# adaLN-modulated Mamba selective scan followed by a top-2 mixture of experts

A Trainium2 kernel in raw Bass, and a series of changes to it. Each change is traced through the code, then its result is given.

The scan phase runs eight groups of sixteen states. PE replicates B into PSUM banks 4 and 5, DVE multiplies (gpsimd for the four `SHARED` states) and scans, gpsimd forms the products, and PE sums them in banks 6 and 7. `outward_y` then projects sixteen token tiles, DVE adds them to `x_tok`, and the second norm and the top-2 routing go quarter by quarter through `pick`, `ranks` and `place_of`. gpsimd scatters each routed row of `h2row` into `xs_dram`, counted per quarter in `sent`. SP then loads 128 rows per slot into `xg`, and an entry of `ready` tells whether an expert's first 128 rows already lie in the first three quarters. Every cross-engine order is a hand-written semaphore wait.

## The inputs

The reference program's inputs, by name, type and shape:

~~~text
L0_attn_hidden_states: float32 [2, 1024, 256]
L0_attn_Wx: float32 [128, 256]
L0_attn_bx: float32 [128]
L0_attn_Wz: float32 [512, 256]
L0_attn_bz: float32 [512]
L0_attn_conv_w: float32 [512, 1, 4]
L0_attn_conv_b: float32 [512]
L0_attn_WB: float32 [128, 256]
L0_attn_WC: float32 [512, 256]
L0_attn_Wdt_down: float32 [128, 256]
L0_attn_Wdt: float32 [512, 128]
L0_attn_bdt: float32 [512]
L0_attn_A_log: float32 [512, 16]
L0_attn_D: float32 [512]
L0_attn_Wout: float32 [256, 512]
L0_attn_bout: float32 [256]
L0_ffn_gate_kernel: float32 [256, 8]
L0_ffn_w0_kernel: float32 [8, 256, 512]
L0_ffn_w1_kernel: float32 [8, 256, 512]
L0_ffn_wo_kernel: float32 [8, 512, 256]
L0_c: float32 [2, 256]
L0_wmod: float32 [256, 1536]
~~~

## The kernel

This version passes the check below. Parts that the changes do not touch are left out, as marked.

~~~python
import itertools
from contextlib import ExitStack
import numpy as np
import concourse.bass as bass
from concourse import mybir
F32 = mybir.dt.float32
BF16 = mybir.dt.bfloat16
U32 = mybir.dt.uint32
I32 = mybir.dt.int32
ALU = mybir.AluOpType
ACT = mybir.ActivationFunctionType
AX = mybir.AxisListType
P = 128
NB = 2
L = 1024
DM = 256
DIN = 512
DXB = 128
DS = 16
DC = 4
NE = 8
MLP = 512
T = NB * L
NT = T // P
NTB = L // P
KD = DM // P
CH = DIN // P
HF = 512
BLK = P // DS
NG = NB * CH
GS = NG * DS
HC = P // DS
HB = P // (DIN // DXB) // DS
PARTS = 3
KM = MLP // P
LAG = 4
RC = 4
HR = 4
PR = 2
SHARED = (2, 6, 10, 14)
OWN = DS - len(SHARED)
NS = (2 * T - NE) // P + NE
EPS = 1e-5
XW = DM + 5
BX, CB, BDT, DD, BZ, CW, AL = 0, CH, 2 * CH, 3 * CH, 4 * CH, 5 * CH, 5 * CH + CH * DC
NCOL = AL + DIN // BLK
CI8, CIS, CYW, CTRI = P, P + NE, P + NE + NS, P + NE + NS + 2 * P - BLK
SPAIRS = (NS - 3) // 2
RT = T + P
XR = NE * RT + 8 * P
NQ = 4
TQ = NT // NQ
NX = NS - NE
assert NS % 2 and NS - T * 2 // P <= 8
def adaln_mamba_moe(nc, x, cols, rows, consts, sels, cT, wmod, wx, wz, wB, wC, wdd, wdt, wout, gate, w0, w1, wo, out):
    ctx = ExitStack()
    with ctx:
        def sb(name, shape, dt=F32):
            return ctx.enter_context(nc.sbuf_tensor(name, shape, dt))
        def sem(name):
            return ctx.enter_context(nc.semaphore(name))
        xs_dram = nc.dram_tensor("expert_in_scratch", (XR, XW), F32, kind="Internal").ap()
        rows_dram = nc.dram_tensor("mod_rows_scratch", (NB, 4 * DM), F32, kind="Internal").ap()
        B_dram = nc.dram_tensor("B_parts_scratch", (NG, PARTS, 32, L), BF16, kind="Internal").ap()
        A_dram = nc.dram_tensor("A_scratch", (DIN, DS), F32, kind="Internal").ap()
        C_dram = nc.dram_tensor("C_scratch", (NB * DIN, L), F32, kind="Internal").ap()
        du_dram = nc.dram_tensor("du_scratch", (NG, P, L), F32, kind="Internal").ap()
        PS = ctx.enter_context(nc.psum_tensor("PS", [P, 8, HF], F32))
# ... lines 69 to 106 left out
        Y = sb("Y", [P, NB * CH * L])
        POOL = 2 * NE * KD * MLP + NT * XW
# ... lines 109 to 230 left out
        w01_in, wo_in, sent, xg_in = sem("w01_in"), sem("wo_in"), [sem(f"sent{q}") for q in range(NQ)], [sem("xg_in0"), sem("xg_in1")]
        xT_mm, xT_done, h0_mm, h01_mm, sil_done, inter_done = (sem(n) for n in ("xT_mm", "xT_done", "h0_mm", "h01_mm", "sil_done", "inter_done"))
        iT_mm, iT_done, oe_mm, yo_done = (sem(n) for n in ("iT_mm", "iT_done", "oe_mm", "yo_done"))
        x2_out, noted, meta_done, gsel_done, yo_free, added = (sem(n) for n in ("x2_out", "noted", "meta_done", "gsel_done", "yo_free", "added"))
        col_in = sem("col_in")
        ident_by_in, wdt_in, wz_in, placed_w = (sem(n) for n in ("ident_by_in", "wdt_in", "wz_in", "placed_w"))
        placed, tails_known, ready_known, arrived = sem("placed"), sem("tails_known"), sem("ready_known"), sem("arrived")
        def by_place(rows):
            return rows.rearrange("(h b) n -> b h n", h=HC)
        def owned_to(k):
            return k - shared_to(k)
        def shared_to(k):
            return sum(j < k for j in SHARED)
        def pair(bank):
            return PS[:, bank:bank + 2, :].rearrange("p a n -> p (a n)")
# ... lines 246 to 249 left out
        def _(sp):
            wmod_rows = wmod.rearrange("(k p) n -> p k n", p=P)
            def x_rows(q):
                sp.dma_start(x_tok[:, 4 * q:4 * q + 4, :], x_dram[:, 4 * q:4 * q + 4, :]).then_inc(x_in[q], 16)
            sp.dma_start(wmod_sb[:, :, 0:2 * DM], wmod_rows[:, :, 0:2 * DM]).then_inc(wmod_col_in, 16)
            x_rows(0)
# ... lines 256 to 263 left out
            sp.dma_start(wz_raw, wz.rearrange("(k p) n -> p k n", p=P)).then_inc(wz_in, 16)
            sp.dma_start(gate_sb[:, :, :], gate.rearrange("(k p) n -> p k n", p=P)).then_inc(w_in, 16)
            for c in range(CH):
                sp.dma_start(wout_sb[:, c, :], by_place(wout[P * c:P * c + P, :])).then_inc(w_in, 16)
            sp.wait_ge(acol_turned, 1)
            sp.dma_start(A_dram.rearrange("(n k) s -> n (k s)", k=BLK), aturn).then_inc(acol_out, 16)
# ... lines 270 to 277 left out
            sp.wait_ge(mod_mm, 2)
            sp.dma_start(row, rows).then_inc(w_in, 16)
            sp.wait_ge(mod_step, 10)
            sp.dma_start(rows_dram.rearrange("b (i n) -> b i n", i=4), mod_rows).then_inc(rows_out, 16)
# ... lines 282 to 284 left out
            def C_to_dram(b, c):
                sp.wait_ge(C_copied, b * CH + c + 2)
                sp.dma_start(C_dram[b * DIN + c * P:b * DIN + c * P + P, :], C_st[:, c % 2, :]).then_inc(C_out[c % 2], 16)
            def taps_of(c):
                for k in range(DC):
                    sp.dma_start(taps[P // DC * k:P // DC * (k + 1), c % 2, :],
                                 x_pad[P // CH * c:P // CH * (c + 1), k:k + L]).then_inc(taps_in[c % 2], 16)
            def du_to_dram(g):
                sp.wait_ge(du_made, g + 1)
                sp.dma_start(du_dram[g], du_st[g % 2]).then_inc(du_out[g % 2], 16)
# ... lines 295 to 312 left out
            for landed, n in [(B_out, CH * (1 + NB) - 1)] + [(o, NB * CH // 2) for o in C_out]:
                sp.wait_ge(landed, 16 * (1 + n))
            sp.sem_inc(stk_free, 1)
            sp.wait_ge(zero_rows, 4)
# ... lines 317 to 319 left out
            def B_of(g2, r):
                sp.dma_start(stk[0:PARTS * 32, r, :],
                             B_dram[bass.ds(g2 * 2 + r, 1)].rearrange("g a i n -> (g a i) n")).then_inc(stk_in[r], 16)
            def du_of(g2, r):
                sp.dma_start(du[:, r, :], du_dram[bass.ds(g2 * 2 + r, 1)].rearrange("g p n -> (g p) n")).then_inc(du_in[r], 16)
            def w0_of(e):
                sp.wait_ge(exp_done, DS * (e + 1))
                sp.dma_start(w0_sb[:, e], w0[e].rearrange("(k p) n -> p k n", p=P)).then_inc(w01_in, 16)
            def C_of(g2, last):
                for r in range(2):
                    for k in range(DS):
                        sp.wait_ge(prod_done, g2 * (2 * DS) + (r * DS + k + 1))
                        sp.dma_start(crep[:, k % RC, :],
                                     C_dram.rearrange("(h s) n -> h s n", s=DS)[bass.ds((g2 * 2 + r) * HC, HC), k, :]
                                     .unsqueeze(0).broadcast_to([DS, HC, L])).then_inc(crep_in[k % RC], 16)
                        if last and k in (3, 7, 11):
                            w0_of(3 * r + k // 4)
# ... lines 337 to 339 left out
                        if k == DS // 2 + 2 and not (last and r == 1):
                            sp.wait_ge(scan_done, g2 * (2 * DS) + (r * DS + 2))
                            du_of(g2 + r, 1 - r)
            sp.wait_ge(z_mm, 1)
# ... lines 344 to 350 left out
            C_of(NG // 2 - 1, True)
            sp.wait_ge(ysum_done, RC + NG * DS)
            w0_of(NG - 2)
            w0_of(NG - 1)
# ... lines 355 to 359 left out
            for q in range(NQ):
                tiles = slice(TQ * q, TQ * q + TQ)
                sp.wait_ge(x2_step, TQ * q + TQ)
                sp.dma_start(out_dram[:, tiles, :], x_tok[:, tiles, :]).then_inc(x2_out, 16)
            def rows_in(first, r):
                sp.dma_start(xg[:, r, :], xs_dram[bass.ds(first, P), :]).then_inc(xg_in[r], 16)
            sp.wait_ge(o_mm, NT)
            sp.wait_ge(ready_known, 1)
            sp.sem_inc(arrived, 1)
            for q in range(NQ - 1):
                sp.wait_ge(sent[q], 16 * 2 * TQ)
            for e in range(NE):
                if e >= 2:
                    sp.wait_ge(xT_mm, e - 1)
                    sp.wait_ge(meta_done, 4 * (e - 1))
                needed = sp.value_load(ready[0:1, e:e + 1], min_val=1, max_val=2)
                sp.wait_ge(arrived, needed)
                rows_in(e * RT, e % 2)
            sp.wait_ge(c_over, 1)
            sp.wait_ge(xs_zeroed, 16)
            sp.wait_ge(arrived, 2)
            def row_of(slot):
                return sp.value_load(rtab[0:1, bass.ds(slot, 1)], min_val=0, max_val=XR - P)
            with sp.Fori(NE // 2 - 1, SPAIRS) as s2:
                for r in range(2):
                    first = row_of(s2 * 2 + (r + 2))
                    sp.wait_ge(xT_mm, s2 * 2 + (r + 1))
# ... lines 387 to 393 left out
        def _(pe):
# ... lines 395 to 401 left out
            pe.wait_ge(ident_in, 16)
            pe.wait_ge(col_in, 16 * 2)
            pe.transpose(PS[0:DIN // BLK, 1, 0:P], col[:, AL:NCOL], ident[:, :]).then_inc(acol_mm, 1)
            pe.wait_ge(conv_by_done, 1)
# ... lines 406 to 431 left out
            with pe.Fori(0, NB) as b:
# ... lines 433 to 437 left out
                def h_cols(k, half):
                    return hT[:, k, bass.ds(b * L + half * HF, HF)]
# ... lines 440 to 450 left out
                def dd_of():
                    pe.wait_ge(dt_free, b * CH + 1)
                    project(4, KD, lambda k: wdd_sb[:, k, :], h_cols, six_mm)
                def B_of():
                    pe.wait_ge(C_copied, b * CH + 1)
                    project(6, KD, lambda k: wB_sb[:, k, :], h_cols, six_mm)
# ... lines 457 to 484 left out
                C_of(3)
            pe.wait_ge(w_in, 16 * (2 + CH))
            pe.wait_ge(u_done, 2 + NB * CH)
            pe.wait_ge(placed_w, 2)
            pe.sem_inc(sz_done, 2)
            with pe.Fori(0, NB) as b:
# ... lines 491 to 499 left out
            def front(g2, r, k):
                n = g2 * (2 * DS) + (r * DS + k + 1)
                if k == 0:
                    pe.wait_ge(stk_in[r], g2 * 16 + 16)
                if k - 1 in SHARED:
                    pe.wait_ge(spread_in, g2 * (2 * len(SHARED)) + (r * len(SHARED) + shared_to(k)))
                else:
                    pe.wait_ge(dbu_done, g2 * (2 * OWN) + (r * OWN + owned_to(k) + 1))
                for half in range(2):
                    m = pe.matmul(PS[:, 4 + half, :], sel[0:PARTS * 32, k, :], stk[0:PARTS * 32, r, HF * half:HF * half + HF],
                                  start=True, stop=True)
                m.then_inc(brep_mm, 1)
                if k == DS - 1:
                    pe.wait_ge(brep_mm, n)
                    pe.sem_inc(stk_free, 1)
            def back(g2, r, k):
                if k == 0:
                    pe.wait_ge(yev_done, g2 * 2 + (r + 1))
                    pe.wait_ge(ud_done, g2 * 2 + (r + 1))
                    for half in range(2):
                        pe.matmul(PS[:, 6 + half, :], ident[:, :],
                                  uT[:, bass.ds(g2 * 2 + r, 1), HF * half:HF * half + HF].rearrange("p c n -> p (c n)"),
                                  start=True, stop=False)
                pe.wait_ge(prod_done, g2 * (2 * DS) + (r * DS + k + 1 + RC))
                for half in range(2):
                    m = pe.matmul(PS[:, 6 + half, :], ident[:, :], prod[:, k % PR, HF * half:HF * half + HF],
                                  start=False, stop=k == DS - 1)
                m.then_inc(ysum_done, 1)
            def outward_y(t):
                b, at = t // NTB, t % NTB * P
                if t == 0:
                    pe.wait_ge(folded, 2)
                    pe.wait_ge(gated, CH)
                if t in (0, 2):
                    pe.wait_ge(scan_done, 2 + NG * DS - (t == 0))
                if t == NTB:
                    pe.wait_ge(gated, CH * NB)
                if t >= 4:
                    pe.wait_ge(x2_step, t - 3)
                for k in range(CH):
                    m = pe.matmul(PS[:, t % 4, 0:DM], uT[:, b * CH + k, at:at + P], (wout0, wout_sb)[b][:, k, :],
                                  start=k == 0, stop=k == CH - 1)
                m.then_inc(o_mm, 1)
            def blocks_of(g2, last):
                for r in range(2):
                    for k in range(DS):
                        if k + LAG < DS:
                            front(g2, r, k + LAG)
                        elif r == 0 or not last:
                            front(g2 + r, 1 - r, k + LAG - DS)
                        if last and r == 1 and k == DS - 2:
                            outward_y(0)
                            outward_y(1)
                        elif last and r == 1 and k == DS - 1:
                            outward_y(2)
                        back(g2, r, k)
            for k in range(LAG):
                front(0, 0, k)
            with pe.Fori(0, NG // 2 - 1) as g2:
                blocks_of(g2, False)
            blocks_of(NG // 2 - 1, True)
            def turn_h2(t):
                pe.wait_ge(h2_rows, t + 1)
                if t >= 2:
                    pe.wait_ge(h2_done, t - 1)
                for k in range(KD):
                    m = pe.transpose(PS[:, 4 + t % 2, P * k:P * k + P], h2row[:, t, P * k:P * k + P], ident[:, :])
                m.then_inc(h2_mm, 1)
            def logits(t):
                q, i = t // TQ, t % TQ
                pe.wait_ge(h2_done, t + 1)
                if q >= 2 and i == 0:
                    pe.wait_ge(rank_read, q - 1)
                for k in range(KD):
                    m = pe.matmul(PS[:, 6 + q % 2, NE * i:NE * i + NE], h2s[:, t % 2, k, :], gate_sb[:, k, :],
                                  start=k == 0, stop=k == KD - 1)
                m.then_inc(g_mm, 1)
            def ranks(q):
                pe.wait_ge(picked, q + 1)
                for i in range(TQ + (q >= NQ - 2)):
                    to = PS[:, 6 + q % 2, P + NE * i:P + NE * i + NE]
                    parts = [(ones, ohs[:, TQ * q + j, :]) for j in range(i)]
                    if q:
                        parts.append((ones, sums[:, q, :]))
                    if i < TQ:
                        parts.append((tri, ohs[:, TQ * q + i, :]))
                    for n, (w, rhs) in enumerate(parts):
                        m = pe.matmul(to, w, rhs, start=n == 0, stop=n == len(parts) - 1)
                m.then_inc(rank_mm, 1)
            for t in range(TQ - 1, 2 * TQ):
                outward_y(t)
            for q in range(NQ):
                first = TQ * q
                turn_h2(first)
                for t in range(first + 1, first + TQ):
                    turn_h2(t)
                    logits(t - 1)
                logits(first + TQ - 1)
                if q < NQ - 2:
                    outward_y(first + 2 * TQ)
                ranks(q)
                if q < NQ - 2:
                    for t in range(first + 2 * TQ + 1, first + 3 * TQ):
                        outward_y(t)
            def turn(s2, r):
                pe.wait_ge(xg_in[r], s2 * 16 + 16)
                pe.wait_ge(xT_done, s2 * 2 + (r + 1))
                for k in range(KD):
                    m = pe.transpose(PS[:, 0, P * k:P * k + P], xg[:, r, P * k:P * k + P], ident[:, :])
                m.then_inc(xT_mm, 1)
            def expert_of(s2, r):
                return pe.value_load(etab[0:1, bass.ds(s2 * 2 + r, 1)], min_val=0, max_val=NE - 1)
            def hidden(s2, r, e=None):
                if e is None:
                    e = expert_of(s2, r)
                pe.wait_ge(xT_done, s2 * 2 + (r + 2))
                pe.wait_ge(inter_done, s2 * 2 + (r + 1))
                for bank, w, ready in ((2 + 2 * r, w0_sb, h0_mm), (3 + 2 * r, w1_sb, h01_mm)):
                    for k in range(KD):
                        m = pe.matmul(PS[:, bank, :], xgT[:, r, k, :],
                                      w[:, bass.ds(e, 1), k, :].rearrange("p e n -> p (e n)"), start=k == 0, stop=k == KD - 1)
                    m.then_inc(ready, 1)
            def turn_inter(s2, r):
                pe.wait_ge(inter_done, s2 * 2 + (r + 3))
# ... lines 624 to 627 left out
            def outward(s2, r):
# ... lines 629 to 634 left out
                m.then_inc(oe_mm, 1)
            pe.wait_ge(x2_step, NT)
            pe.wait_ge(w01_in, 16 * 2 * NE)
            pe.wait_ge(wo_in, 16 * NE)
# ... lines 639 to 662 left out
        def _(act):
            act.dma_start(cT_sb, cT.rearrange("(k p) n -> p k n", p=P)).then_inc(cT_in, 16)
            act.dma_start(ident[:, :], consts[:, 0:P]).then_inc(ident_in, 16)
            act.dma_start(ident_by, by_place(consts[:, 0:P])).then_inc(ident_by_in, 16)
            act.dma_start(col[:, 0:AL], by_place(cols[:, 0:AL])).then_inc(col_in, 16)
            act.dma_start(col[:, AL:NCOL], cols[:, AL:NCOL]).then_inc(col_in, 16)
            act.wait_ge(cT_in, 16)
            act.activation(sc, cT_sb, ACT.Silu).then_inc(silu_c, 1)
# ... lines 671 to 683 left out
            def decay_rates():
                act.wait_ge(acol_in, 16 * CH)
                for n in range(NB):
                    act.activation(negA[:, n, :], acol[:, :, :].rearrange("p c s -> p (c s)"), ACT.Exp).then_inc(col_done, 1)
            def place_columns(dst, src):
                act.activation(dst.rearrange("p (t b h) -> p t b h", b=DS, h=HC),
                               src.rearrange("p (t h b) -> p t b h", b=DS, h=HC), ACT.Copy).then_inc(placed_w, 1)
# ... lines 691 to 722 left out
                def ln_w(c):
                    act.wait_ge(sp_w, b * CH + (c + 1))
                    act.activation(spl[:, c % 2, :], spw[:, c % 2, :], ACT.Ln).then_inc(sp_ln, 1)
# ... lines 726 to 772 left out
            def spread_B(g2, r, k):
                act.wait_ge(brep_mm, g2 * (2 * DS) + (r * DS + k + 1))
                act.activation(spread[:, :], pair(4), ACT.Copy).then_inc(spread_in, 1)
# ... lines 776 to 780 left out
            def skip(g2, r):
                chunk = uT[:, bass.ds(g2 * 2 + r, 1), :]
                act.activation(chunk, chunk, ACT.Copy, scale=Dcol[:, bass.ds(g2 * 2 + r, 1)]).then_inc(ud_done, 1)
# ... lines 784 to 831 left out
        def _(dve):
            dve.wait_ge(ident_by_in, 16)
            dve.tensor_reduce(heads, ident_by.rearrange("p (h i s) -> p h s i", h=HB, s=DS), AX.X, ALU.add).then_inc(heads_done, 1)
            def measured_x(q):
                dve.wait_ge(x_in[q], 16)
                for t in range(4 * q, 4 * q + 4):
                    dve.bn_stats(stat[:, t, :], x_tok[:, t, :]).then_inc(stat_done, 1)
            def gathered_x(b):
                for t in range(NTB * b, NTB * b + NTB):
                    dve.wait_ge(stat_done, t + 1)
                    dve.bn_aggr(mv[:, t, :], stat[:, t, :]).then_inc(aggr_done, 1)
            def normal_x(b):
                dve.wait_ge(rstd_done, b * 2 + 2)
                for j in range(2):
                    if b:
                        dve.wait_ge(turned, (b - 1) * 2 + (j + 1))
                    for t in range(4):
                        at = b * NTB + (4 * j + t)
                        dve.tensor_scalar(xn[:, j, t, :], x_tok[:, at, :], mv[:, at, 0:1],
                                          rstd[:, at:at + 1], ALU.subtract, ALU.mult).then_inc(xn_done, 1)
            measured_x(0)
            dve.wait_ge(heads_done, 1)
            dve.wait_ge(col_in, 16 * 2)
            dve.tensor_tensor(conv_by.rearrange("p c (k r) -> p (c k) r", k=DC),
                              heads.rearrange("p h s -> p (h s)").unsqueeze(1).broadcast_to([P, CH * DC, HB * DS]),
                              col[:, CW:CW + CH * DC].unsqueeze(2).broadcast_to([P, CH * DC, HB * DS]), ALU.mult).then_inc(conv_by_done, 1)
            measured_x(1)
            gathered_x(0)
            dve.wait_ge(acol_mm, 1)
# ... lines 861 to 864 left out
            dve.wait_ge(mod_step, 1)
            dve.tensor_scalar(modc[:, KD:2 * KD, :], modc[:, KD:2 * KD, :], 1.0, None, ALU.add).then_inc(mod_step, 1)
            normal_x(0)
            measured_x(2)
# ... lines 869 to 873 left out
            dve.tensor_copy(mod_rows[:, 1, :], PS[0:NB, 1, DM:2 * DM]).then_inc(mod_step, 1)
            dve.tensor_scalar(mod_rows[:, 2, :], PS[0:NB, 1, 0:DM], 1.0, None, ALU.add).then_inc(mod_step, 1)
            normal_x(1)
            dve.wait_ge(mod_step, 6)
            gates = mod_rows[:, 0:2, :].rearrange("p i n -> p (i n)")
            dve.tensor_scalar(gate_tmp[:, 0], gates, 0.0, 2.0, ALU.is_ge, ALU.mult).then_inc(mod_step, 1)
            dve.scalar_tensor_tensor(gate_tmp[:, 1], gates, -1.0, gates, ALU.mult, ALU.max).then_inc(mod_step, 1)
            dve.wait_ge(mod_step, 8)
            dve.tensor_scalar(gate_tmp[:, 1], gate_tmp[:, 1], 0.25, None, ALU.max).then_inc(mod_step, 1)
            dve.wait_ge(mod_step, 9)
            dve.scalar_tensor_tensor(gates, gate_tmp[:, 0], -1.0, gate_tmp[:, 1], ALU.add, ALU.mult).then_inc(mod_step, 1)
            dve.memset(zrow[:, :], 0.0).then_inc(zero_rows, 1)
            dve.wait_ge(small_in, 16 * 3)
            dve.tensor_reduce(since[:, :], tri_f[:, :], AX.X, ALU.add).then_inc(zero_rows, 1)
            dve.wait_ge(zero_rows, 2)
            dve.tensor_scalar(zrow[:, DM:DM + 1], since[:, :], float(1 - P), None, ALU.add).then_inc(zero_rows, 1)
            dve.wait_ge(zero_rows, 3)
            dve.tensor_scalar(since[:, :], since[:, :], float(T + 1 - P), None, ALU.add).then_inc(zero_rows, 1)
            for b in range(NB):
                dve.tensor_copy(Dcol[:, CH * b:CH * b + CH], col[:, DD:DD + CH]).then_inc(d_done, 1)
            dve.wait_ge(col_done, NB)
            dve.tensor_scalar(negA[:, :, :], negA[:, :, :], -1.0, None, ALU.mult).then_inc(col_done, 1)
            dve.memset(x_pad[:, 0:DC - 1], 0.0).then_inc(zero_done, 1)
            dve.tensor_scalar(bdt2[:, :], col[:, BDT:BDT + CH], 2.0, None, ALU.mult).then_inc(zero_done, 1)
            dve.wait_ge(placed_w, 2)
            dve.sem_inc(sp_min, 2)
            with dve.Fori(0, NB) as b:
                def one_plus(c):
                    dve.wait_ge(sp_exp, b * CH + (c + 1))
                    dve.tensor_scalar(spw[:, c % 2, :], spa[:, c % 2, :], 1.0, None, ALU.add).then_inc(sp_w, 1)
                def rounding(c):
                    dve.wait_ge(sp_ln, b * CH + (c + 1))
                    dve.scalar_tensor_tensor(spw[:, c % 2, :], spw[:, c % 2, :], -1.0, spa[:, c % 2, :],
                                             ALU.add, ALU.subtract).then_inc(sp_k, 1)
                def delta_of(c):
                    dve.wait_ge(sp_k, b * CH + (c + 1))
                    dve.tensor_tensor(spl[:, c % 2, :], spl[:, c % 2, :], spw[:, c % 2, :], ALU.subtract).then_inc(sp_sub, 1)
                    dve.wait_ge(sp_sub, b * CH + (c + 1))
                    dve.tensor_tensor(spl[:, c % 2, :], spl[:, c % 2, :], spa[:, c % 2, :], ALU.min).then_inc(sp_min, 1)
                    dve.wait_ge(sp_min, b * CH + (c + 3))
                    dve.wait_ge(dt_free, b * CH + (c + 2))
                    chunk = delta[:, bass.ds(b * CH + c, 1), :]
                    dve.tensor_tensor(chunk, spl[:, c % 2:c % 2 + 1, :], chunk, ALU.add).then_inc(delta_done, 1)
                def copy_C(c):
                    dve.wait_ge(C_mm, b * CH + (c + 1))
                    dve.wait_ge(C_out[c % 2], b * 32 + 16 * (c // 2 + 1))
                    dve.tensor_copy(C_st[:, c % 2, :], pair(6)).then_inc(C_copied, 1)
# ... lines 921 to 923 left out
                dve.tensor_copy(B_st, pair(6)).then_inc(six_copied, 1)
                dve.wait_ge(B_hi, b + 1)
                dve.tensor_tensor(B_st, B_st, B_parts[:, 0, :], ALU.subtract).then_inc(B_rest, 1)
                one_plus(1)
                dve.wait_ge(B_mid, b + 1)
                dve.tensor_tensor(B_parts[:, 2, :], B_st, B_parts[:, 1, :], ALU.subtract).then_inc(B_lo, 1)
                copy_C(0)
                rounding(0)
                rounding(1)
                delta_of(0)
                copy_C(1)
                delta_of(1)
                copy_C(2)
                one_plus(2)
                copy_C(3)
                one_plus(3)
                rounding(2)
                rounding(3)
                delta_of(2)
                delta_of(3)
            dve.wait_ge(w_in, 16 * (2 + CH))
            dve.wait_ge(grow_in, 16)
            ga = [grow[:, b, 0, :].unsqueeze(1) for b in range(NB)]
            dve.tensor_tensor(wout0[:, :, :], wout_sb[:, :, :], ga[0].broadcast_to([P, CH, DM]), ALU.mult).then_inc(folded, 1)
            dve.wait_ge(folded, 1)
            dve.tensor_tensor(wout_sb[:, :, :], wout_sb[:, :, :], ga[1].broadcast_to([P, CH, DM]), ALU.mult).then_inc(folded, 1)
            dve.wait_ge(folded, 2)
            for b in range(NB):
                mine = x_tok[:, NTB * b:NTB * b + NTB, :]
                dve.tensor_tensor(grow[:, b, 0, :], grow[:, b, 0, :], row, ALU.mult).then_inc(bout_done, 1)
                dve.wait_ge(bout_done, 2 * b + 1)
                dve.tensor_tensor(mine, mine, ga[b].broadcast_to([P, NTB, DM]), ALU.add).then_inc(bout_done, 1)
            def drive(g2, r, k):
                n = r * DS + k
                if k == 0:
                    dve.wait_ge(du_in[r], g2 * 16 + 16)
                dve.wait_ge(brep_mm, g2 * (2 * DS) + (n + 1))
                dve.wait_ge(scan_done, g2 * (2 * DS) + (n + 1))
                dve.tensor_tensor(dbu[:, owned_to(k) % 2, :], pair(4), du[:, r, :], ALU.mult).then_inc(dbu_done, 1)
            def scan(g2, r, k):
                n = r * DS + k
                dve.wait_ge(exp_done, g2 * (2 * DS) + (n + 1))
                if k in SHARED:
                    driven = spread[:, :]
                    dve.wait_ge(shared_done, g2 * (2 * len(SHARED)) + (r * len(SHARED) + shared_to(k) + 1))
                else:
                    driven = dbu[:, owned_to(k) % 2, :]
                    dve.wait_ge(dbu_done, g2 * (2 * OWN) + (r * OWN + owned_to(k) + 2))
                dve.wait_ge(prod_done, g2 * (2 * DS) + (n + RC - HR + 1))
                dve.tensor_tensor_scan(hst[:, k % HR, :], pair(2 * (k % 2)), driven, 0.0,
                                       ALU.mult, ALU.add).then_inc(scan_done, 1)
            def driven_of(g2, last):
                for r in range(2):
                    for k in range(1, DS):
# ... lines 978 to 988 left out
            def step(ins):
                ins.then_inc(route_step, 1)
                route[0] += 1
            def settled():
                dve.wait_ge(route_step, route[0])
            def route_tables():
                dve.wait_ge(ysum_done, RC + NG * DS)
                step(dve.tensor_copy(tri, tri_f[:, :]))
                step(dve.memset(ones, 1.0))
                step(dve.memset(onef, 1.0))
                step(dve.tensor_scalar(e_rows, iota8[:, :], float(RT), None, ALU.mult))
                step(dve.tensor_copy(ef[:, 0:NE], iota8[:, :]))
                step(dve.tensor_copy(etab[:, 0:NE], iota8[:, :]))
                settled()
                step(dve.tensor_scalar(own_row, e_rows, since[:, :], float(T), ALU.subtract, ALU.add))
            def added_y(t):
                dve.wait_ge(o_mm, t + 1)
                dve.tensor_tensor(x_tok[:, t, :], PS[:, t % 4, 0:DM], x_tok[:, t, :], ALU.add).then_inc(x2_step, 1)
            def measured(t):
                dve.wait_ge(x2_step, t + 1)
                dve.bn_stats(stat[:, t, :], x_tok[:, t, :]).then_inc(stat2_done, 1)
            def gathered(t):
                dve.wait_ge(stat2_done, t + 1)
                dve.bn_aggr(mv[:, t, :], stat[:, t, :]).then_inc(aggr2_done, 1)
            def centre(t):
                if t >= TQ:
                    dve.wait_ge(h2_rows, t - TQ + 1)
                dve.wait_ge(aggr2_done, t + 1)
                dve.scalar_tensor_tensor(x2n[:, t % TQ, :], x_tok[:, t, :], mv[:, t, 0:1], grow[:, t // NTB, 2, :],
                                         ALU.subtract, ALU.mult).then_inc(centred, 1)
            def h2_of(t):
                dve.wait_ge(centred, t + 1)
                dve.wait_ge(rstd2_done, 2 * (t // TQ) + 2)
                dve.scalar_tensor_tensor(h2row[:, t, 0:DM], x2n[:, t % TQ, :], rstd[:, t:t + 1], grow[:, t // NTB, 3, :],
                                         ALU.mult, ALU.add).then_inc(h2_rows, 1)
            def pick(q):
                tiles = slice(TQ * q, TQ * q + TQ)
                dve.wait_ge(g_mm, TQ * q + TQ)
                step(dve.tensor_copy(lgt[:, tiles, :].rearrange("p t n -> p (t n)"), PS[:, 6 + q % 2, 0:TQ * NE]))
                settled()
                for t in range(TQ * q, TQ * q + TQ):
                    dve.max(top8[:, t, :], lgt[:, t, :]).then_inc(max_done, 1)
                for t in range(TQ * q, TQ * q + TQ):
                    dve.wait_ge(max_done, t + 1)
                    dve.max_index(i8[:, t, :], top8[:, t, :], lgt[:, t, :]).then_inc(index_done, 1)
                dve.tensor_tensor(w12[:, 0, tiles], top8[:, tiles, 1], top8[:, tiles, 0], ALU.subtract).then_inc(gap_done, 1)
                dve.wait_ge(index_done, TQ * q + TQ)
                step(dve.tensor_copy(idx2[:, q].rearrange("p i t -> p t i"), i8[:, tiles, 0:2]))
                settled()
                step(dve.tensor_tensor(oh[:, q], iota8[:, :].unsqueeze(1).unsqueeze(1).broadcast_to([P, 2, TQ, NE]),
                                       idx2[:, q].unsqueeze(3).broadcast_to([P, 2, TQ, NE]), ALU.is_equal))
                settled()
                step(dve.tensor_tensor(ohs[:, tiles, :], oh[:, q, 0], oh[:, q, 1], ALU.add))
                settled()
                dve.sem_inc(picked, 1)
                if q < NQ - 1:
                    step(dve.tensor_reduce(gsum[:, q, :], ohs[:, tiles, :].rearrange("p t n -> p n t"), AX.X, ALU.add))
                    settled()
                    if q:
                        step(dve.tensor_tensor(sums[:, q + 1, :], sums[:, q, :], gsum[:, q, :], ALU.add))
                    else:
                        step(dve.tensor_copy(sums[:, q + 1, :], gsum[:, q, :]))
            def weights(q):
                tiles = slice(TQ * q, TQ * q + TQ)
                dve.wait_ge(ex_done, q + 1)
                step(dve.tensor_scalar(w12[:, 2, tiles], w12[:, 1, tiles], 1.0, None, ALU.add))
                step(dve.tensor_copy(h2row[:, tiles, DM + 2], idx2[:, q, 0, :]))
                settled()
                step(dve.reciprocal(w12[:, 2, tiles], w12[:, 2, tiles]))
                settled()
                step(dve.tensor_tensor(h2row[:, tiles, DM + 4], w12[:, 1, tiles], w12[:, 2, tiles], ALU.mult))
                settled()
                step(dve.tensor_tensor(h2row[:, tiles, DM + 3], w12[:, 2, tiles], h2row[:, tiles, DM + 4], ALU.subtract))
            def place_of(q):
                tiles = slice(TQ * q, TQ * q + TQ)
                dve.wait_ge(rank_mm, q + 1)
                step(dve.tensor_tensor(place[:, tiles, :], PS[:, 6 + q % 2, P:P + TQ * NE].rearrange("p (t n) -> p t n", n=NE),
                                       e_rows.unsqueeze(1).broadcast_to([P, TQ, NE]), ALU.add))
                settled()
                dve.sem_inc(rank_read, 1)
                step(dve.tensor_tensor(ohp[:, q], oh[:, q], place[:, tiles, :].unsqueeze(1).broadcast_to([P, 2, TQ, NE]), ALU.mult))
                settled()
                step(dve.tensor_reduce(posf[:, q], ohp[:, q], AX.X, ALU.add))
                settled()
                step(dve.tensor_copy(posu[:, :, tiles], posf[:, q]))
                settled()
                dve.sem_inc(placed, 1)
                if q == NQ - 2:
                    step(dve.tensor_scalar(late, PS[:, 6 + q % 2, P + TQ * NE:P + TQ * NE + NE], float(P), 1.0,
                                           ALU.is_lt, ALU.add))
                    settled()
                    dve.tensor_copy(ready[:, :], late).then_inc(ready_known, 1)
            def gate_y(c):
                dve.wait_ge(yev_done, 1 + c + 1)
                dve.tensor_tensor(uT[:, c, :], uT[:, c, :], szT[:, c, :], ALU.mult).then_inc(gated, 1)
            def residual(q):
                first = TQ * q
                added_y(first)
                for t in range(first + 1, first + TQ):
                    added_y(t)
                    measured(t - 1)
                measured(first + TQ - 1)
                for t in range(first, first + TQ):
                    gathered(t)
            def normal_h2(q):
                for t in range(TQ * q, TQ * q + TQ):
                    centre(t)
                for t in range(TQ * q, TQ * q + TQ):
                    h2_of(t)
            residual(0)
            gate_y(NG - 1)
            normal_h2(0)
            route_tables()
            for q in range(NQ):
                if q < NQ - 1:
                    residual(q + 1)
                pick(q)
                weights(q)
                place_of(q)
                if q < NQ - 1:
                    normal_h2(q + 1)
            step(dve.tensor_copy(cnt, PS[:, 6 + (NQ - 1) % 2, P + TQ * NE:P + TQ * NE + NE]))
            settled()
            dve.tensor_tensor(tail_row[:, :], cnt, own_row, ALU.add).then_inc(tails_known, 1)
            step(dve.tensor_scalar(cnti, cnt, -1.0, 0.0, ALU.add, ALU.max))
            dve.wait_ge(tails_known, 1)
            settled()
            step(dve.tensor_scalar(cnti, cnti, 7, None, ALU.arith_shift_right))
# ... lines 1117 to 1145 left out
            def noted_of(s2, r):
# ... lines 1147 to 1150 left out
                dve.tensor_copy(btab[:, slot], xg[:, r, DM + 1:DM + 2]).then_inc(meta_done, 1)
                dve.tensor_scalar(ptab[:, slot], xg[:, r, DM:DM + 1], -1.0, float(T), ALU.mult, ALU.add).then_inc(meta_done, 1)
                dve.wait_ge(meta_done, s2 * 8 + (4 * r + 1))
                dve.tensor_tensor(wtab[:, slot], wsel[:, slot], xg[:, r, DM + 4:DM + 5], ALU.add).then_inc(meta_done, 1)
# ... lines 1155 to 1189 left out
        def _(gp):
            gp.memset(nhalf[:, :], -0.5).then_inc(nhalf_done, 1)
            gp.wait_ge(nhalf_done, 1)
            for b in range(NB):
                half = slice(NTB * b, NTB * b + NTB)
                gp.wait_ge(aggr_done, NTB * b + NTB)
                gp.tensor_scalar(rstd[:, half], mv[:, half, 1], EPS, None, ALU.add).then_inc(rstd_done, 1)
                gp.wait_ge(rstd_done, 2 * b + 1)
                gp.tensor_tensor(rstd[:, half], rstd[:, half], nhalf[:, half], ALU.pow).then_inc(rstd_done, 1)
            for g in range(NG):
# ... lines 1200 to 1203 left out
                if g >= 2:
                    gp.wait_ge(du_out[g % 2], 16 * (g // 2))
                gp.tensor_tensor(du_st[g % 2], delta[:, g, :], uT[:, g, :], ALU.mult).then_inc(du_made, 1)
            def weigh(g2, r, k):
                n = r * DS + k
                gp.wait_ge(scan_done, g2 * (2 * DS) + (n + 3))
                gp.wait_ge(crep_in[k % RC], g2 * (2 * DS // RC * 16) + (n // RC + 1) * 16)
                gp.wait_ge(ysum_done, g2 * (2 * DS) + (n + RC - PR + 1))
                gp.tensor_tensor(prod[:, k % PR, :], hst[:, k % HR, :], crep[:, k % RC, :], ALU.mult).then_inc(prod_done, 1)
            def gate_y(g2, r):
                chunk = bass.ds(g2 * 2 + r, 1)
                gp.wait_ge(yev_done, g2 * 2 + (r + 2))
                gp.sem_inc(passed, 1)
                gp.tensor_tensor(uT[:, chunk, :], uT[:, chunk, :], szT[:, chunk, :], ALU.mult).then_inc(gated, 1)
            def weighed_of(g2, first):
                for r in range(2):
                    for k in range(DS):
                        if k + 2 in SHARED:
                            share(g2, r, k + 2)
                        weigh(g2, r, k)
                        if k == RC + 2 and not (first and r == 0):
                            gate_y(g2 - (1 - r), 1 - r)
            def share(g2, r, k):
                gp.wait_ge(du_in[r], g2 * 16 + 16)
                gp.wait_ge(spread_in, g2 * (2 * len(SHARED)) + (r * len(SHARED) + shared_to(k) + 1))
                gp.tensor_tensor(spread[:, :], spread[:, :], du[:, r, :], ALU.mult).then_inc(shared_done, 1)
            gp.sem_inc(ysum_done, RC)
            weighed_of(0, True)
            with gp.Fori(1, NG // 2) as g2:
                weighed_of(g2, False)
            gp.wait_ge(ysum_done, RC + NG * DS)
            gp.memset(h2row[:, 0:NTB, DM + 1], 0.0)
            gp.memset(h2row[:, NTB:NT, DM + 1], 1.0).then_inc(noted, 1)
            gp.tensor_scalar(h2row[:, :, DM], iota_s[:, 0:NT], float(-P), since[:, :], ALU.mult, ALU.add).then_inc(noted, 1)
            def rstd_of(q):
                tiles = slice(TQ * q, TQ * q + TQ)
                gp.wait_ge(aggr2_done, TQ * q + TQ)
                gp.tensor_scalar(rstd[:, tiles], mv[:, tiles, 1], EPS, None, ALU.add).then_inc(rstd2_done, 1)
                gp.wait_ge(rstd2_done, 2 * q + 1)
                gp.tensor_tensor(rstd[:, tiles], rstd[:, tiles], nhalf[:, tiles], ALU.pow).then_inc(rstd2_done, 1)
            def send(q, part):
                for t, i in list(itertools.product(range(TQ * q, TQ * q + TQ), range(2)))[part]:
                    gp.indirect_dma_start(out=xs_dram, out_offset=bass.IndirectOffsetOnAxis(ap=posu[:, i, t:t + 1], axis=0),
                                          in_=h2row[:, t, :], in_offset=None).then_inc(sent[q], 16)
            rstd_of(0)
            rstd_of(1)
            gp.wait_ge(noted, 2)
            for q in range(NQ):
                gp.wait_ge(placed, q + 1)
                if q < NQ - 2:
                    send(q, slice(0, 3))
                    rstd_of(q + 2)
                    send(q, slice(3, 2 * TQ))
                else:
                    send(q, slice(0, 2 * TQ))
            gp.wait_ge(tails_known, 1)
            for e in range(NE):
                gp.indirect_dma_start(out=xs_dram, out_offset=bass.IndirectOffsetOnAxis(ap=tail_row[:, e:e + 1], axis=0),
                                      in_=zrow[:, :], in_offset=None).then_inc(sent[NQ - 1], 16)
            gp.wait_ge(sent[NQ - 1], 16 * (2 * TQ + NE))
            gp.sem_inc(arrived, 1)
            gp.wait_ge(x2_out, 16 * 4)
            gp.sem_inc(yo_free, 2)
            for slot in range(NS):
                gp.wait_ge(yo_done, 2 + slot + 1)
                if slot:
                    gp.wait_ge(added, 16 * slot)
# ... lines 1271 to 1275 left out
def kernel(**inputs):
# ... lines 1277 to 1282 left out
    def by_channel(v):
        v = v.reshape(CH, P, -1)
        return v.transpose(1, 0, 2).reshape(P, -1)
    def repeated(v):
        v = v.reshape(DXB // DS, 1, DS, -1)
        return _np.broadcast_to(v, (DXB // DS, DIN // DXB, DS, v.shape[-1])).reshape(DIN, -1)
# ... lines 1289 to 1311 left out
    for name, v in arrays.items():
        v = _np.ascontiguousarray(v)
        feeds[f"in_{name}"] = v
        args.append(nc.dram_tensor(f"in_{name}", v.shape, _mybir.dt.from_np(v.dtype), kind="ExternalInput").ap())
    args.append(nc.dram_tensor("out", (T, DM), _mybir.dt.float32, kind="ExternalOutput").ap())
# ... lines 1317 to 1320 left out
~~~

## The check

Each version is built for the chip and then run in the instruction-level simulator with its race detector on. The run must end, and the outputs must be finite and agree with the reference within bounds. A version can fail by a data race (a PSUM bank conflict among them), a semaphore race, a deadlock, NaN or inf, wrong values, a read of memory that it has not written, or a refusal by the build. The simulator fills memory that was never written with NaN and refuses most reads of bytes that still belong to an earlier tile.

## Change 1, to the kernel above

~~~diff
--- before.py
+++ after.py
@@ -365,7 +365,6 @@
                 sp.dma_start(xg[:, r, :], xs_dram[bass.ds(first, P), :]).then_inc(xg_in[r], 16)
             sp.wait_ge(o_mm, NT)
             sp.wait_ge(ready_known, 1)
-            sp.sem_inc(arrived, 1)
             for q in range(NQ - 1):
                 sp.wait_ge(sent[q], 16 * 2 * TQ)
             for e in range(NE):
~~~

The change removes the `sp.sem_inc(arrived, 1)` that SP issues after its waits on `o_mm` and `ready_known`. Two things are to be checked: whether the remaining increments of `arrived` bring it to every value that SP waits for, up to `arrived >= 2`, and whether an expert whose `ready` entry is 1 can be loaded by `rows_in` without waiting for something that depends on it.

Two printed lines raise `arrived` before the change: `sp.sem_inc(arrived, 1)` on SP and `gp.sem_inc(arrived, 1)` on gpsimd, each run once. With SP's line gone the total is 1. The values awaited are `needed`, which is 1 or 2 because `late` is `ALU.is_lt` plus 1, and the unconditional `sp.wait_ge(arrived, 2)` after the expert loop.

An entry of 1 now waits for gpsimd's increment, which stands behind `sent[NQ - 1]` reaching 256. Those sixteen DMAs follow `placed` and `tails_known` from DVE and need no `rows_in`, so there is no circle here and the load goes ahead.

The wait for 2 cannot be met; an entry of 2 would stop SP inside the loop for the same reason. SP parks in front of `with sp.Fori(NE // 2 - 1, SPAIRS)`, which loads slots from 8 on. `turn` for slot 8 needs `xg_in[0]` at 80, but four even experts gave 64, so PE parks. gpsimd, already past its one increment, waits in its slot loop on `yo_done`. Nothing is left to raise `arrived`: deadlock.

Verdict: it deadlocks.

Result: the version deadlocked.

~~~text
DeadlockException: Deadlock detected!
simulate(): machine quiescent with 5 timeline(s) still parked — deadlock:
  The program has branches, so an instruction said to be still to come may never run.
  Core 0: SP is stuck at I-706 (RegisterMove, just before kernel.py:381): arrived (Sem248) is 1 and must be >= 2. Everything found on this core that adds to it has run; PL I-5114 (EventSemaphore, just before kernel.py:1271) is the last in program order.
  Core 0: PE is stuck at I-5445 (FusedRegOps, just before kernel.py:607): xg_in0 (Sem222) is 64 and must be >= 80. SP I-740 (DMACopy, kernel.py:365) would add 16, but comes 10 instructions after I-706, where SP is stuck; 1 more instruction would add to it.
[cut]
~~~

## Change 2, to the kernel above

~~~diff
--- before.py
+++ after.py
@@ -372,8 +372,8 @@
                 if e >= 2:
                     sp.wait_ge(xT_mm, e - 1)
                     sp.wait_ge(meta_done, 4 * (e - 1))
-                needed = sp.value_load(ready[0:1, e:e + 1], min_val=1, max_val=2)
-                sp.wait_ge(arrived, needed)
+                landed = sp.value_load(ready[0:1, e:e + 1], min_val=1, max_val=16 * (2 * TQ + NE))
+                sp.wait_ge(sent[NQ - 1], landed)
                 rows_in(e * RT, e % 2)
             sp.wait_ge(c_over, 1)
             sp.wait_ge(xs_zeroed, 16)
~~~

SP's loop over the experts now uses the value loaded from `ready` as the count to await on `sent[NQ - 1]` instead of `arrived`, with a larger `max_val`. Two things are to be checked: whether each value written to `ready` is a count of `sent[NQ - 1]` that covers the rows `rows_in` then reads, and whether `arrived` still reaches 2 for the later wait.

`late` is written as `ALU.is_lt` against `float(P)` plus 1.0, so `ready` holds only 1 or 2; the larger `max_val` does not alter that. `sent[NQ - 1]` is raised by sixteen indirect DMAs of 16 each, eight from `send(q, slice(0, 2 * TQ))` and eight tails, and none waits for another to land. The Trainium skill's DMA page says engines finish independently, and that with several DMAs in flight on one semaphore a partial count does not tell which data landed.

The first three quarters make 12 * 128 * 2 = 3072 picks over eight experts, so some expert has at least 384 and an entry of 1. Its wait for `sent[NQ - 1]` >= 1 can be met by more than one of these DMAs: a semaphore race. At an entry of 1 a chip would still read landed rows, since the waits on `sent[0]` to `sent[2]` cover them. An entry of 2 would cover nothing it stands for.

`arrived` keeps both increments, SP's before the loop and gpsimd's after the full 256, so the later wait for 2 holds.

Verdict: it fails with a semaphore race.

Result: the version failed with a semaphore race.

~~~text
SemaphoreRace: SP (I-613) waits for semaphore $221 sent3 >= 1, which can be met by Pool (I-5067) (incremented it to 16) and also by Pool (I-5110) (incremented it to 240): on hardware the wait may pass after either.
~~~

## Change 3, to the kernel above

This one passes the check and is taken as given; later changes start from it.

~~~diff
--- before.py
+++ after.py
@@ -235,6 +235,8 @@
         col_in = sem("col_in")
         ident_by_in, wdt_in, wz_in, placed_w = (sem(n) for n in ("ident_by_in", "wdt_in", "wz_in", "placed_w"))
         placed, tails_known, ready_known, arrived = sem("placed"), sem("tails_known"), sem("ready_known"), sem("arrived")
+        def o_bank(t):
+            return (4, 5)[t] if t < 2 else (t - 2) % 4
         def by_place(rows):
             return rows.rearrange("(h b) n -> b h n", h=HC)
         def owned_to(k):
@@ -530,14 +532,16 @@
                 if t == 0:
                     pe.wait_ge(folded, 2)
                     pe.wait_ge(gated, CH)
-                if t in (0, 2):
-                    pe.wait_ge(scan_done, 2 + NG * DS - (t == 0))
+                    pe.wait_ge(dbu_done, 1 + NG * OWN)
+                    pe.wait_ge(spread_in, NG * len(SHARED))
+                if t in (2, 4):
+                    pe.wait_ge(scan_done, 2 + NG * DS - (t == 2))
                 if t == NTB:
                     pe.wait_ge(gated, CH * NB)
-                if t >= 4:
+                if t >= 6:
                     pe.wait_ge(x2_step, t - 3)
                 for k in range(CH):
-                    m = pe.matmul(PS[:, t % 4, 0:DM], uT[:, b * CH + k, at:at + P], (wout0, wout_sb)[b][:, k, :],
+                    m = pe.matmul(PS[:, o_bank(t), 0:DM], uT[:, b * CH + k, at:at + P], (wout0, wout_sb)[b][:, k, :],
                                   start=k == 0, stop=k == CH - 1)
                 m.then_inc(o_mm, 1)
             def blocks_of(g2, last):
@@ -547,12 +551,13 @@
                             front(g2, r, k + LAG)
                         elif r == 0 or not last:
                             front(g2 + r, 1 - r, k + LAG - DS)
-                        if last and r == 1 and k == DS - 2:
+                        ending = last and r == 1 and k >= DS - 3
+                        if ending and k == DS - 3:
                             outward_y(0)
                             outward_y(1)
-                        elif last and r == 1 and k == DS - 1:
-                            outward_y(2)
                         back(g2, r, k)
+                        if ending:
+                            outward_y(k - DS + 5)
             for k in range(LAG):
                 front(0, 0, k)
             with pe.Fori(0, NG // 2 - 1) as g2:
@@ -586,7 +591,7 @@
                     for n, (w, rhs) in enumerate(parts):
                         m = pe.matmul(to, w, rhs, start=n == 0, stop=n == len(parts) - 1)
                 m.then_inc(rank_mm, 1)
-            for t in range(TQ - 1, 2 * TQ):
+            for t in range(5, 2 * TQ):
                 outward_y(t)
             for q in range(NQ):
                 first = TQ * q
@@ -992,7 +997,7 @@
             def settled():
                 dve.wait_ge(route_step, route[0])
             def route_tables():
-                dve.wait_ge(ysum_done, RC + NG * DS)
+                dve.wait_ge(prod_done, RC + NG * DS)
                 step(dve.tensor_copy(tri, tri_f[:, :]))
                 step(dve.memset(ones, 1.0))
                 step(dve.memset(onef, 1.0))
@@ -1003,7 +1008,7 @@
                 step(dve.tensor_scalar(own_row, e_rows, since[:, :], float(T), ALU.subtract, ALU.add))
             def added_y(t):
                 dve.wait_ge(o_mm, t + 1)
-                dve.tensor_tensor(x_tok[:, t, :], PS[:, t % 4, 0:DM], x_tok[:, t, :], ALU.add).then_inc(x2_step, 1)
+                dve.tensor_tensor(x_tok[:, t, :], PS[:, o_bank(t), 0:DM], x_tok[:, t, :], ALU.add).then_inc(x2_step, 1)
             def measured(t):
                 dve.wait_ge(x2_step, t + 1)
                 dve.bn_stats(stat[:, t, :], x_tok[:, t, :]).then_inc(stat2_done, 1)
@@ -1093,12 +1098,14 @@
             def normal_h2(q):
                 for t in range(TQ * q, TQ * q + TQ):
                     centre(t)
+                if q == 0:
+                    dve.wait_ge(ysum_done, RC + NG * DS)
                 for t in range(TQ * q, TQ * q + TQ):
                     h2_of(t)
             residual(0)
+            route_tables()
+            normal_h2(0)
             gate_y(NG - 1)
-            normal_h2(0)
-            route_tables()
             for q in range(NQ):
                 if q < NQ - 1:
                     residual(q + 1)
~~~

## Change 4, on top of change 3

~~~diff
--- before.py
+++ after.py
@@ -591,20 +591,26 @@
                     for n, (w, rhs) in enumerate(parts):
                         m = pe.matmul(to, w, rhs, start=n == 0, stop=n == len(parts) - 1)
                 m.then_inc(rank_mm, 1)
-            for t in range(5, 2 * TQ):
-                outward_y(t)
-            for q in range(NQ):
+            def scored(q):
                 first = TQ * q
                 turn_h2(first)
                 for t in range(first + 1, first + TQ):
                     turn_h2(t)
                     logits(t - 1)
                 logits(first + TQ - 1)
-                if q < NQ - 2:
-                    outward_y(first + 2 * TQ)
+            outward_y(TQ + 1)
+            for q in range(NQ):
+                scored(q)
+                if q == 0:
+                    outward_y(TQ + 2)
+                elif q == 1:
+                    outward_y(3 * TQ)
                 ranks(q)
-                if q < NQ - 2:
-                    for t in range(first + 2 * TQ + 1, first + 3 * TQ):
+                if q == 0:
+                    for t in range(TQ + 3, 3 * TQ):
+                        outward_y(t)
+                elif q == 1:
+                    for t in range(3 * TQ + 1, NT):
                         outward_y(t)
             def turn(s2, r):
                 pe.wait_ge(xg_in[r], s2 * 16 + 16)
@@ -1106,7 +1112,21 @@
             route_tables()
             normal_h2(0)
             gate_y(NG - 1)
-            for q in range(NQ):
+            for t in (TQ, TQ + 1):
+                added_y(t)
+            for t in (TQ, TQ + 1):
+                measured(t)
+            pick(0)
+            weights(0)
+            place_of(0)
+            added_y(TQ + 2)
+            added_y(TQ + 3)
+            measured(TQ + 2)
+            measured(TQ + 3)
+            for t in range(TQ, 2 * TQ):
+                gathered(t)
+            normal_h2(1)
+            for q in range(1, NQ):
                 if q < NQ - 1:
                     residual(q + 1)
                 pick(q)
@@ -1238,10 +1258,6 @@
             weighed_of(0, True)
             with gp.Fori(1, NG // 2) as g2:
                 weighed_of(g2, False)
-            gp.wait_ge(ysum_done, RC + NG * DS)
-            gp.memset(h2row[:, 0:NTB, DM + 1], 0.0)
-            gp.memset(h2row[:, NTB:NT, DM + 1], 1.0).then_inc(noted, 1)
-            gp.tensor_scalar(h2row[:, :, DM], iota_s[:, 0:NT], float(-P), since[:, :], ALU.mult, ALU.add).then_inc(noted, 1)
             def rstd_of(q):
                 tiles = slice(TQ * q, TQ * q + TQ)
                 gp.wait_ge(aggr2_done, TQ * q + TQ)
@@ -1253,16 +1269,24 @@
                     gp.indirect_dma_start(out=xs_dram, out_offset=bass.IndirectOffsetOnAxis(ap=posu[:, i, t:t + 1], axis=0),
                                           in_=h2row[:, t, :], in_offset=None).then_inc(sent[q], 16)
             rstd_of(0)
+            gp.wait_ge(ysum_done, RC + NG * DS)
+            gp.memset(h2row[:, 0:NTB, DM + 1], 0.0)
+            gp.memset(h2row[:, NTB:NT, DM + 1], 1.0).then_inc(noted, 1)
+            gp.tensor_scalar(h2row[:, :, DM], iota_s[:, 0:NT], float(-P), since[:, :], ALU.mult, ALU.add).then_inc(noted, 1)
+            gp.wait_ge(noted, 2)
+            gp.wait_ge(placed, 1)
+            send(0, slice(0, 1))
             rstd_of(1)
-            gp.wait_ge(noted, 2)
-            for q in range(NQ):
+            send(0, slice(1, 6))
+            rstd_of(2)
+            send(0, slice(6, 2 * TQ))
+            gp.wait_ge(placed, 2)
+            send(1, slice(0, 3))
+            rstd_of(3)
+            send(1, slice(3, 2 * TQ))
+            for q in range(2, NQ):
                 gp.wait_ge(placed, q + 1)
-                if q < NQ - 2:
-                    send(q, slice(0, 3))
-                    rstd_of(q + 2)
-                    send(q, slice(3, 2 * TQ))
-                else:
-                    send(q, slice(0, 2 * TQ))
+                send(q, slice(0, 2 * TQ))
             gp.wait_ge(tails_known, 1)
             for e in range(NE):
                 gp.indirect_dma_start(out=xs_dram, out_offset=bass.IndirectOffsetOnAxis(ap=tail_row[:, e:e + 1], axis=0),
~~~

The change routes the first quarter before the second quarter's residual is complete, reordering `outward_y`, `added_y`, `pick(0)` and `place_of(0)`, and interleaves gpsimd's `rstd_of` calls with its sends. Two things are to be checked: whether the PE, DVE and gpsimd orders let every wait on `x2_step`, `rank_mm`, `placed` and `rstd2_done` be met, and whether each `send` finds its `h2row` rows and `posu` entries complete.

PE now issues tiles 0 to 5, `scored(0)`, tile 6, `ranks(0)`, tiles 7 to 11, `scored(1)`, tile 12, `ranks(1)`, tiles 13 to 15. Ahead of `pick(0)` DVE adds only tiles 0 to 5, whose `o_mm` increments precede `scored(0)`. Tile 6 needs `x2_step` 3, given by `residual(0)`, so `ranks(0)` is reached and `place_of(0)` gets `rank_mm` 1. Tiles 8 to 11 need `x2_step` 5 to 8, from tiles 4 to 7, and 12 to 15 need 9 to 12, from `residual(2)`. `rstd_of(1)` follows `placed` 1, which DVE raises before `gathered(4)`; `rstd_of(3)` follows `placed` 2, raised before `residual(3)`. No wait depends on a later one.

The fills of columns `DM` and `DM + 1` are awaited through `noted` 2 before the first `send`. `turn_h2` awaits `h2_rows`, so `g_mm` 4, which `pick(0)` awaits, implies four finished tiles of `h2row`. `settled()` covers the `weights` columns and `posu` before `dve.sem_inc(placed, 1)`. Quarter 0 is sent in parts of 1, 5 and 2 and quarter 1 in 3 and 5, eight each, matching SP's 128.

Verdict: it passes the check.

Result: the version passed the check.
